# A change to a kernel

A Trainium2 kernel in raw Bass for eight cores. Each change is traced through the code before it is run; then its result is given, and at the end why.

## The inputs

From the reference program:

~~~python
kernel_name = 'mk_seq_preln_d1_jaxref_1024_6810e4'
def setup_inputs(seed: int = 0):
    np.random.seed(seed)
    _w = jnp.asarray
    def _L0_attn_setup():
        import jax, jax.numpy as jnp
        import numpy as np
        D_MODEL = 1024
        N_HEAD = 16
        HEAD_DIM = D_MODEL // N_HEAD
        LN_EPS = 1e-05
        def _split_heads(y, B, T):
            return y.reshape(B, T, N_HEAD, HEAD_DIM).transpose(1, 0, 2, 3)
        def _layernorm(y, gamma, beta):
            mu = jnp.mean(y, axis=-1, keepdims=True)
            var = jnp.mean(jnp.square(y - mu), axis=-1, keepdims=True)
            return (y - mu) * jax.lax.rsqrt(var + LN_EPS) * gamma + beta
        key = jax.random.key(seed)
        ks = jax.random.split(key, 8)
        B, T = (2, 2048)
        s = 1.0 / np.sqrt(D_MODEL)
        x = jax.random.normal(ks[0], (B, T, D_MODEL), dtype=jnp.float32)
        Wq = jax.random.uniform(ks[1], (D_MODEL, D_MODEL), jnp.float32, -s, s)
        Wk = jax.random.uniform(ks[2], (D_MODEL, D_MODEL), jnp.float32, -s, s)
        Wv = jax.random.uniform(ks[3], (D_MODEL, D_MODEL), jnp.float32, -s, s)
        Wg = jax.random.uniform(ks[4], (D_MODEL, D_MODEL), jnp.float32, -s, s)
        Wo = jax.random.uniform(ks[5], (D_MODEL, D_MODEL), jnp.float32, -s, s)
        gamma = jnp.ones((D_MODEL,), jnp.float32)
        beta = jnp.zeros((D_MODEL,), jnp.float32)
        return {'x': x, 'Wq': Wq, 'Wk': Wk, 'Wv': Wv, 'Wg': Wg, 'Wo': Wo, 'gamma': gamma, 'beta': beta}
    _L0_attn_in = _L0_attn_setup()
    def _L0_ffn_setup():
        import jax, jax.numpy as jnp
        import numpy as np
        DIM = 1024
        HIDDEN = 3072
        SCALE = 1.0 / 127.0
        def _dequant(w_int, dtype):
            return w_int.astype(dtype) * jnp.asarray(SCALE, dtype)
        key = jax.random.key(seed)
        k_x, k_g, k_u, k_d = jax.random.split(key, 4)
        x = jax.random.normal(k_x, (4, 2048, DIM), dtype=jnp.float32)
        w_gate = jax.random.randint(k_g, (HIDDEN, DIM), -127, 128, dtype=jnp.int32)
        w_up = jax.random.randint(k_u, (HIDDEN, DIM), -127, 128, dtype=jnp.int32)
        w_down = jax.random.randint(k_d, (DIM, HIDDEN), -127, 128, dtype=jnp.int32)
        return {'x': x, 'w_gate': w_gate, 'w_up': w_up, 'w_down': w_down}
    _L0_ffn_in = _L0_ffn_setup()
    _d = {
        "L0_attn_x": _L0_attn_in["x"],
        "L0_attn_Wq": _L0_attn_in["Wq"],
        "L0_attn_Wk": _L0_attn_in["Wk"],
        "L0_attn_Wv": _L0_attn_in["Wv"],
        "L0_attn_Wg": _L0_attn_in["Wg"],
        "L0_attn_Wo": _L0_attn_in["Wo"],
        "L0_attn_gamma": _L0_attn_in["gamma"],
        "L0_attn_beta": _L0_attn_in["beta"],
        "L0_ffn_w_gate": _L0_ffn_in["w_gate"],
        "L0_ffn_w_up": _L0_ffn_in["w_up"],
        "L0_ffn_w_down": _L0_ffn_in["w_down"],
    }
    _x0 = _d["L0_attn_x"]
    _d["L0_attn_x"] = jax.random.normal(jax.random.fold_in(jax.random.key(seed), 1), (1, 16384, 1024), dtype=_x0.dtype)
    del _x0
    return _d
~~~

## The kernel

This version passes the check below. Parts that the changes do not touch are left out, as marked.

~~~python
import numpy as np
import concourse.bass as bass
import concourse.mybir as mybir
from concourse.bass_utils import run_bass_kernel_spmd
F32 = mybir.dt.float32
BF16 = mybir.dt.bfloat16
I32 = mybir.dt.int32
AF = mybir.ActivationFunctionType
ALU = mybir.AluOpType
NCORES = 8
D = 1024
C = 64
TILE = 128
T_OWN = 2048
WU = 256
T_ALL = T_OWN + WU
HID = 3072
NHC = HID // TILE
SCL = 1.0 / 127.0
EPS = 1e-5
NW = 18
NT = [2, 4, 4, 4, 4]
TB = [0, 2, 6, 10, 14]
NG = 5
V_RING = 7
NS = 6
NKT = 2
F_EARLY = 6
def group_of(w):
    return 0 if w < 2 else 1 + (w - 2) // 4
def place(w):
    return w if w < 2 else (w - 2) % 4
def projections(g):
    a, n = TB[g], NT[g]
    out = []
    values = [(a + i, hf) for i in range(n) for hf in range(2)]
    for p in range(8):
        out.append(("G", g, p))
        if p not in (2, 3) or g == NG - 1:
            out += [("V", *v) for v in values[0:1]]
            del values[0:1]
        if p:
            out.append(("L", g, p - 1))
    out += [("L", g, 7), ("ec", g)]
    out += [("K", g, p) for p in range(8)]
    if g:
        out += [("Q", g, p) for p in range(8)]
    out += [("V", *v) for v in values]
    return out
def hidden_order():
    early = [(hc, t4) for h3 in range(0, F_EARLY, 3) for t4 in range(2) for hc in range(h3, h3 + 3)]
    early += [(hc, 2) for hc in range(F_EARLY)]
    late = [(hc, 3) for hc in (*range(2, F_EARLY), 0, 1)]
    rest = [(hc, t4) for hc in range(F_EARLY, NHC) for t4 in range(4)]
    return early, late, rest
def order():
    out = []
    tiles = ("G", "V", "K", "Q", "F", "KT")
    def take(queue, n):
        got = []
        while queue and n:
            got.append(queue.pop(0))
            n -= got[-1][0] in tiles
        while queue and queue[0][0] not in tiles and not n:
            got.append(queue.pop(0))
        return got
    out += [("ln1", 0), ("ln1", 1), ("warm", 30, 7), ("n1", 0), ("T", 0, -2)]
    for w in range(1, NS):
        out += [("warm", 7 if w == 1 else 5, 7), ("n1", w)]
        out += [("ln1", w + 1)] * (w + 1 < NS) + [("T", w, -2)]
    gates = [(g, p) for hf in range(2) for g in range(2) for p in range(4 * hf, 4 * hf + 4)]
    for i, u in enumerate(gates):
        out += [("G", *u)] + [("L", *gates[i - 1])] * (i > 0)
    values = [("V", w, hf) for w in range(NS) for hf in range(2)]
    out += take(values, 1) + [("L", *gates[-1]), ("ec", 0), ("ec", 1)] + take(values, 4)
    out += [("ln1", 6), ("n1", 6)] + take(values, 3) + [("ln1", 7), ("n1", 7)] + values
    out += [("K", 0, p) for p in range(8)] + [("KT", 0, -1), ("KT", 1, -1)]
    for p in range(8):
        out.append(("K", 1, p))
        if p in (0, 2):
            out.append(("T", 6 + p // 2, -2))
        elif p in (3, 5):
            out += [("ln1", 8 + p // 5), ("n1", 8 + p // 5)]
    rest = [("Q", 1, p) for p in range(8)]
    out += [("A", 0), ("vs", 2)] + take(rest, 1) + [("T", 8, -2), ("ln1", 10), ("n1", 10), ("wo",), ("xr", 2), ("xr", 3)] + take(rest, 2)
    out += [("A", 1)] + take(rest, 1) + [("KT", 2, -2)]
    for j in range(4):
        out += take(rest, 1) + [("wm", j)] * (j < 2)
    out += [("T", 9, -2), ("wm", 2), ("wm", 3)]
    early, late, last = hidden_order()
    weights = {12: (0, 1), 13: (2, 3), 14: (4, 5)}
    rows = {12: (0, 1, 2, 3), 13: (4, 5, 6, 7), 14: (8, 9)}
    for g in range(1, NG):
        if g + 1 < NG:
            queue = projections(g + 1)
            if g + 1 == NG - 1:
                queue += [("F", *early[0], "g"), ("F", *early[0], "u")]
            counts = [(3, 2, 1, 0, 2)] * 4
        else:
            queue = [("F", hc, t4, k) for hc, t4 in early[1:] for k in "gu"]
            counts = [(3, 3, 0, 0, 1)] * 4
        for i in range(4):
            w = TB[g] + i
            n = counts[i]
            out.append(("A", w))
            out += [("wgu", hc, w) for hc in weights.get(w, ())]
            out += take(queue, 1)
            if w == 2:
                out += [("wm", 4), ("wm", 5)]
            if w + 1 < NW:
                out.append(("KT", w + 1, w))
            out += take(queue, n[0] - 1)
            out.append(("B", w))
            if w == 2:
                out += [("wm", 6), ("wm", 7)]
            out += [("x2t", r) for r in rows.get(w, ())]
            out += take(queue, 1)
            out += [("Y", w, w), ("ry", w)]
            out += take(queue, 1)
            if w >= 3:
                out.append(("X2", w - 1, w))
            out += take(queue, n[1] - 2)
            if w + 9 < NW:
                out.append(("ln1", w + 9))
            out += take(queue, n[2])
            if w + 9 < NW:
                out.append(("n1", w + 9))
            out.append(("C", w))
            out += take(queue, n[3])
            out.append(("ln2", w))
            out += take(queue, 2 if w == NW - 1 else 1)
            if w + 8 < NW:
                out.append(("T", w + 8, w))
            out += take(queue, n[4] - 1)
            out.append(("n2", w))
            if w + 2 < NW:
                out.append(("xr", w + 2))
        out += queue
    out.append(("X2", NW - 1, NW - 1))
    out += [("F", hc, t4, k) for hc, t4 in late for k in "gu"]
    for i, (hc, t4) in enumerate(last):
        if t4 == 0:
            out.append(("wgu", hc))
        out += [("F", hc, t4, "g"), ("F", hc, t4, "u")]
        if t4 == 2 and hc % 2 == 0 and 3 <= hc // 2 < 11:
            out.append(("wd", hc // 2 - 3))
    out += [("rs", 0), ("rs", 1)]
    for ts in range(16):
        out += [("D", ts, 0), ("D", ts, 1)]
        if ts + 2 < 16:
            out.append(("rs", ts + 2))
    return out
class Own:
    def __init__(self, sem):
        self.n = {}
        self.last = (sem, 0)
    def saw(self, sem, n=None):
        self.n[sem.name] = n or self.n.get(sem.name, 0) + 1
        self.last = (sem, self.n[sem.name])
def build_program():
    nc = bass.Bass("TRN2", target_bir_lowering=False)
    xs = nc.dram_tensor("xs", [T_ALL, D], F32, kind="ExternalInput")
    wqT = nc.dram_tensor("wqT", [D, D], F32, kind="ExternalInput")
    wkT = nc.dram_tensor("wkT", [D, D], F32, kind="ExternalInput")
    wvT = nc.dram_tensor("wvT", [D, D], F32, kind="ExternalInput")
    wgT = nc.dram_tensor("wgT", [2 * TILE, 8 * 512], F32, kind="ExternalInput")
    woT = nc.dram_tensor("woT", [D, D], F32, kind="ExternalInput")
    gamT = nc.dram_tensor("gamT", [TILE, 8], F32, kind="ExternalInput")
    betT = nc.dram_tensor("betT", [TILE, 8], F32, kind="ExternalInput")
    wgi = nc.dram_tensor("wgi", [HID, D], I32, kind="ExternalInput")
    wui = nc.dram_tensor("wui", [HID, D], I32, kind="ExternalInput")
    wdi = nc.dram_tensor("wdi", [HID, D], I32, kind="ExternalInput")
    out = nc.dram_tensor("out", [T_OWN, D], F32, kind="ExternalOutput")
    x2d = nc.dram_tensor("x2d", [T_OWN, D], F32)
    a2d = nc.dram_tensor("a2d", [10 * TILE, D], BF16)
    tri = np.triu(np.ones((C, C), np.float32))
    maskt = nc.inline_tensor(np.tile(tri, (2, 8)), "mask_rep")
    squares = [np.eye(TILE, dtype=np.float32), np.ones((TILE, TILE), np.float32)]
    sqt = nc.inline_tensor(np.concatenate(squares, 1), "squares")
    KB = 1024
    BASE = 16512
    def at(name, cols, dtype, kb):
        return nc.alloc_sbuf_tensor_at(name, [TILE, cols], dtype, offset=int(BASE + kb * KB))
    s_wg = at("s_wg", 8 * D, BF16, 0)
    s_wk = at("s_wk", 8 * D, BF16, 16)
    s_wq = at("s_wq", 8 * D, BF16, 32)
    s_wv = at("s_wv", 8 * D, BF16, 48)
    s_wo = at("s_wo", 8 * D, BF16, 64)
    s_xT = [at(f"s_xT{i}", 4096, BF16, 80 + 8 * i) for i in range(2)]
    s_q = [at(f"s_q{i}", 4096, BF16, 96 + 8 * i) for i in range(2)]
    s_k = [at(f"s_k{i}", 4096, BF16, 112 + 8 * i) for i in range(2)]
    s_V = [at(f"s_V{i}", D, BF16, 128 + 2 * i) for i in range(V_RING)]
    s_VS = [at(f"s_VS{i}", D, BF16, 142 + 2 * i) for i in range(2)]
    s_km = [at(f"s_km{i}", D, BF16, 146 + 2 * i) for i in range(2)]
    s_x = [at(f"s_x{i}", D, F32, 150 + 4 * i) for i in range(2)]
    s_xn = [at(f"s_xn{i}", D, BF16, 158 + 2 * i) for i in range(2)]
    s_e = [at(f"s_e{i}", 512, F32, kb) for i, kb in enumerate((162, 164, 166))]
    s_S = [at(f"s_S{i}", 512, BF16, 168 + i) for i in range(2)]
    s_P = [at(f"s_P{i}", D, BF16, 170 + 2 * i) for i in range(2)]
    s_y = at("s_y", D, BF16, 174)
    s_yT = at("s_yT", D, BF16, 176)
    s_h = [at(f"s_h{i}", 512, BF16, 180 + i) for i in range(3)]
    s_ht = at("s_ht", 512, F32, 183)
    s_xr = [at(f"s_xr{i}", D, F32, 185 + 4 * i) for i in range(2)]
    s_a2 = [at(f"s_a2{i}", D, BF16, 193 + 2 * i) for i in range(2)]
    s_mask = at("s_mask", 512, BF16, 197)
    s_bw = at("s_bw", D, BF16, 198)
    s_ec = [at(f"s_ec{i}", 64, F32, 200 + 0.25 * i) for i in range(2)]
    s_c = at("s_c", 2 * TILE, BF16, 202.25)
    c_id, c_ones = s_c[:, 0:TILE], s_c[:, TILE:2 * TILE]
    s_on = at("s_on", 512, BF16, 178)
    s_eps = at("s_eps", 1, F32, 202)
    s_gam = at("s_gam", 8, F32, 201)
    s_bet = at("s_bet", 8, F32, 201.0625)
    s_st = [at(f"s_st{i}", 32, F32, 201.125 + 0.125 * i) for i in range(6)]
    s_gb = at("s_gb", D, BF16, 170)
    s_gm = at("s_gm", D, F32, 193)
    s_xs = [s_x[0], s_x[1], s_xr[0], s_xr[1], at("s_xs4", D, F32, 170), at("s_xs5", D, F32, 174)]
    s_x2T = [at(f"s_x2T{i}", 4096, BF16, kb) for i, kb in enumerate((0, 8, 48, 56))]
    s_wgu = [at(f"s_wgu{i}", 2048, BF16, kb) for i, kb in enumerate((16, 20, 24, 28, 162, 158))]
    hff_kb = [32, 36, 40, 44, 88, 92]
    hff_kb += [kb for kb in range(64, 144, 4) if kb not in hff_kb]
    s_hff = [at(f"s_hff{i}", 2048, BF16, hff_kb[i]) for i in range(NHC)]
    s_wd = at("s_wd", NHC * D, BF16, 144)
    s_x2 = [at(f"s_x2{i}", D, F32, 192 + 4 * i) for i in range(2)]
    s_act = [at(f"s_act{i}", 512, F32, 203 + 2 * i) for i in range(2)]
    s_aT = [at(f"s_aT{i}", D, BF16, 203 + 2 * i) for i in range(2)]
    p_ring = [nc.alloc_psum_tensor(f"p_r{i}", [TILE, 512], F32) for i in range(4)]
    p_b = [nc.alloc_psum_tensor(f"p_b{i}", [TILE, 512], F32) for i in range(2)]
    p_s = [nc.alloc_psum_tensor(f"p_s{i}", [TILE, 512], F32) for i in range(2)]
    S = nc.alloc_semaphore
    w_in = {n: S(f"w_{n}") for n in ("wg0", "wg1", "wk", "wv", "wq", "wo", "sq", "c")}
    x_in = [S(f"x_in{i}") for i in range(NS)]
    gm_in, bw_in = S("gm_in"), S("bw_in")
    xr_in = [S(f"xr_in{i}") for i in range(2)]
    x2_out = [S(f"x2_out{i}") for i in range(2)]
    a2_out = [S(f"a2_out{i}") for i in range(2)]
    x2t_in = [S(f"x2t_in{i}") for i in range(3)]
    wgu_in = [S(f"wgu_in{i}") for i in range(6)]
    wd_in = S("wd_in")
    rs_in = [S(f"rs_in{i}") for i in range(2)]
    o_out = [S(f"o_out{i}") for i in range(2)]
    pe_g, pe_v, pe_k, pe_q = S("pe_g"), S("pe_v"), S("pe_k"), S("pe_q")
    pe_wo, pe_qk, pe_st, pe_y = S("pe_wo"), S("pe_qk"), S("pe_st"), S("pe_y")
    pe_t, pe_kt, pe_ty, pe_t2 = S("pe_t"), S("pe_kt"), S("pe_ty"), S("pe_t2")
    pe_o, pe_f, pe_d = S("pe_o"), S("pe_f"), S("pe_d")
    a_e, a_S, a_E, a_v, a_y, a_si = S("a_e"), S("a_S"), S("a_E"), S("a_v"), S("a_y"), S("a_si")
    a_r1 = S("a_r1")
    a_xn, a_a2, a_m, a_ry = S("a_xn"), S("a_a2"), S("a_m"), S("a_ry")
    v_m, v_s1, v_k, v_q, v_ec = S("v_m"), S("v_s1"), S("v_k"), S("v_q"), S("v_ec")
    v_bw, v_wo, v_mask, v_add, v_h = S("v_bw"), S("v_wo"), S("v_mask"), S("v_add"), S("v_h")
    v_xn, v_c, v_v = S("v_xn"), S("v_c"), S("v_v")
    tx, tk, ty, t2 = S("tx"), S("tk"), S("ty"), S("t2")
    v_yv, v_gm = S("v_yv"), S("v_gm")
    v_ys, v_o, v_s2, v_hff, v_res = S("v_ys"), S("v_o"), S("v_s2"), S("v_hff"), S("v_res")
    g_vs, g_xb, g_gb = S("g_vs"), S("g_xb"), S("g_gb")
    steps = order()
    RING = {"T": 1, "KT": 1, "Y": 1, "X2": 1, "G": 1, "V": 1, "K": 1, "Q": 1, "F": 1, "D": 1, "C": 2, "wo": 2}
    p_ring = p_ring + p_b + p_s
    bank = {}
    n_ring = 0
    n_banks = 8
    for st in steps:
        if st == ("A", 0):
            n_ring, n_banks = 0, 4
        for i in range(RING.get(st[0], 0)):
            bank[(*st, i)] = n_ring % n_banks
            n_ring += 1
    f_at = {}
    for st in steps:
        if st[0] == "F" and st[3] == "g":
            f_at[st[1:3]] = len(f_at)
    n_of = {}
# ... lines 274 to 278 left out
    def decays(g):
        return 1 + max(n_of[(g, p)] for p in range(8))
    def real(w):
        return w - 2
    def by_scalar(kind, at_w):
        if at_w < 0:
            return at_w == -2
        return kind == "Y" if at_w >= TB[-1] else place(at_w) >= 2
    def values_in(e, w):
        if w < NS:
            e.wait_ge(v_v, 2 * (w + 1))
        else:
            e.wait_ge(a_v, 2 * (w - NS + 1))
    def as_turned(b):
        return p_ring[b][:].bitcast(BF16)
    def xt_of(w):
        g, wl = group_of(w), place(w)
        return s_xT[g % 2][:].rearrange("p (j q c) -> p j q c", j=8, q=4)[:, :, wl, :]
    def rows_free(e, w):
        g = group_of(w)
        if g >= 2:
            e.wait_ge(pe_v, 2 * TB[g - 1])
            e.wait_ge(pe_k, 8 * (g - 1))
            e.wait_ge(pe_q, 8 * (g - 2))
    def x2t_of(r):
        return s_x2T[r // 4][:].rearrange("p (j q c) -> p j q c", j=8, q=4)[:, :, r % 4, :]
    def st_of(w):
        return s_st[w if w < NS else w % 2]
    def wgu_of(hc):
        return (4 + hc, 1) if hc < 2 else ((hc - 2) % 4, (hc - 2) // 4 + 1)
    def rows_of(w):
        if w < NS:
            return s_xs[w], x_in[w], 16
        return s_x[w % 2], x_in[w % 2], 16 * ((w - NS) // 2 + 2)
    def centre(e, j, sem):
        for hf in range(2):
            part = s_wo[:, D * j + 512 * hf:D * j + 512 * (hf + 1)]
            e.scalar_tensor_tensor(part, part, s_gam[:, j:j + 1], s_gm[:, 512 * hf:512 * (hf + 1)],
                                   ALU.mult, ALU.subtract).then_inc(sem, 1)
    def attention_over(e):
        e.wait_ge(pe_o, 32)
        e.wait_ge(a_a2, 16)
        e.wait_ge(x2_out[0], 16 * 8)
        e.wait_ge(x2_out[1], 16 * 8)
        e.wait_ge(t2, 16)
    def tensor_program(t):
        busy = [None] * 8
        def ring(key):
            b = bank[key]
            if busy[b] is not None:
                t.wait_ge(*busy[b])
            return b
        for st in steps:
            kind = st[0]
            if kind == "warm":
                t.wait_ge(v_m, 1)
                for _ in range(st[1]):
                    t.matmul(p_ring[st[2]][:], s_h[0][:, 0:TILE], s_h[0][:], start=True, stop=True)
            elif kind == "T":
                w = st[1]
                if w == 0:
                    t.wait_ge(w_in["sq"], 16)
                t.wait_ge(*((v_xn, w + 1) if w < NS else (a_xn, w - NS + 1)))
                b = ring((*st, 0))
                for q in range(8):
# ... lines 344 to 391 left out
            elif kind == "V":
# ... lines 393 to 401 left out
                mm.then_inc(pe_v, 1)
                busy[b] = (v_v, 2 * w + hf + 1) if w < NS else (a_v, 2 * (w - NS) + hf + 1)
            elif kind in ("K", "Q"):
                g, p = st[1:]
# ... lines 406 to 531 left out
    def vector_program(v):
        own = Own(v_m)
        def moments(src, st, sem):
            for hf in range(2):
                v.bn_stats(st[:, 6 * hf:6 * hf + 6], src[:, 512 * hf:512 * (hf + 1)]).then_inc(v_m, 1)
                own.saw(v_m)
            v.wait_ge(*own.last)
            v.bn_aggr(st[:, 12:14], st[:, 0:12]).then_inc(v_m, 1)
            own.saw(v_m)
            v.wait_ge(*own.last)
            v.tensor_scalar(st[:, 15:16], st[:, 12:13], -1.0, None, ALU.mult).then_inc(sem, 1)
            own.saw(sem)
# ... lines 544 to 552 left out
        for st in steps:
            kind = st[0]
            if kind == "ln1":
                w = st[1]
                x, sem, n = rows_of(w)
                v.wait_ge(sem, n)
                if w >= NS:
                    v.wait_ge(*((v_xn, w - NS + 1) if w < NS + 2 else (a_xn, w - NS - 1)))
                moments(x, st_of(w), v_s1)
            elif kind == "n1" and st[1] < NS:
                w = st[1]
                sm = s_st[w]
                v.wait_ge(a_r1, w + 1)
                if w >= 2:
                    v.wait_ge(pe_t, w - 1)
                v.tensor_scalar(s_xn[w % 2][:], s_xs[w][:], sm[:, 12:13], sm[:, 14:15],
                                ALU.subtract, ALU.mult).then_inc(v_xn, 1)
                own.saw(v_xn)
# ... lines 571 to 601 left out
            elif kind == "L":
# ... lines 603 to 610 left out
                own.saw(v_c)
            elif kind == "V" and st[1] < NS:
                w, hf = st[1:]
                v.wait_ge(pe_v, 2 * w + hf + 1)
# ... lines 615 to 727 left out
                own.saw(v_res)
    def scalar_program(s):
        own = Own(a_m)
        def roots(sm, sem):
            s.activation(sm[:, 16:17], sm[:, 13:14], AF.Ln, bias=s_eps[:]).then_inc(a_m, 1)
            own.saw(a_m)
            s.wait_ge(*own.last)
            s.activation(sm[:, 14:15], sm[:, 16:17], AF.Exp, scale=-0.5).then_inc(sem, 1)
            own.saw(sem)
        def normed(dst, src, sm, free, sem):
            roots(sm, a_m)
            s.wait_ge(*own.last)
            s.activation(sm[:, 17:18], sm[:, 15:16], AF.Copy, scale=sm[:, 14:15]).then_inc(a_m, 1)
            own.saw(a_m)
            s.wait_ge(*own.last)
            if free is not None:
                s.wait_ge(*free)
            s.activation(dst[:], src[:], AF.Identity, scale=sm[:, 14:15], bias=sm[:, 17:18]).then_inc(sem, 1)
            own.saw(sem)
        s.wait_ge(v_m, 2)
        s.activation(s_st[5][:, 16:17], s_eps[:], AF.Ln).then_inc(a_m, 1)
        own.saw(a_m)
        for st in steps:
            kind = st[0]
            if kind == "G":
                n = n_of[st[1:]]
                nt = NT[st[1]] * TILE
                s.wait_ge(pe_g, n + 1)
                if n >= 3:
                    s.wait_ge(a_E, 2 * (n - 2))
                s.activation(s_e[n % 3][:, 0:nt], p_ring[bank[(*st, 0)]][:, 0:nt], AF.Exp, scale=-1.0).then_inc(a_e, 1)
                s.wait_ge(a_e, n + 1)
                if n >= 2:
                    s.wait_ge(v_c, n - 1)
                s.activation(s_S[n % 2][:, 0:nt], s_e[n % 3][:, 0:nt], AF.Ln, bias=1.0).then_inc(a_S, 1)
            elif kind == "ln1" and st[1] < NS:
                w = st[1]
                s.wait_ge(v_s1, w + 1)
                roots(s_st[w], a_r1)
            elif kind == "n1" and st[1] >= NS:
                w = st[1]
                s.wait_ge(v_s1, w + 1)
                normed(s_xn[w % 2], s_x[w % 2], s_st[w % 2], (pe_t, w - 1), a_xn)
            elif kind == "ry":
                r = st[1] - 2
                s.wait_ge(v_yv, r + 1)
                roots(s_st[2 + r % 2], a_ry)
            elif kind == "n2":
                w = st[1]
                r = w - 2
                s.wait_ge(v_s2, r + 1)
                if r < 2:
                    free = (v_wo, 16)
                else:
                    free = (pe_t2, r - 1)
                normed(s_a2[w % 2], s_xr[w % 2], s_st[4 + w % 2], free, a_a2)
            elif kind == "L":
                g, p = st[1:]
                n = n_of[(g, p)]
                nt = NT[g] * TILE
                s.wait_ge(v_c, n + 1)
                if g >= 2 and p == 0:
                    if g > 2:
                        s.wait_ge(pe_y, real(TB[g - 1]))
                    else:
                        s.wait_ge(pe_st, 4)
                cum = s_e[n % 3][:, 0:nt]
                s.activation(s_q[g % 2][:, 512 * p:512 * p + nt], cum, AF.Exp, scale=-1.0).then_inc(a_E, 1)
                s.activation(s_k[g % 2][:].rearrange("p (w q t) -> p w q t", q=8, t=TILE)[:, 0:NT[g], p, :],
                             cum.rearrange("p (w t) -> p w t", t=TILE), AF.Exp, scale=1.0).then_inc(a_E, 1)
            elif kind == "V" and st[1] >= NS:
                w, hf = st[1:]
                s.wait_ge(pe_v, 2 * w + hf + 1)
                if w >= V_RING and hf == 0:
                    s.wait_ge(pe_st, 2 * (w - V_RING + 1))
                    if w - V_RING >= 2:
                        s.wait_ge(pe_y, real(w - V_RING) + 1)
                        s.wait_ge(g_vs, 2 * (real(w - V_RING) + 1))
                s.activation(s_V[w % V_RING][:, 512 * hf:512 * (hf + 1)], p_ring[bank[(*st, 0)]][:],
                             AF.Copy).then_inc(a_v, 1)
            elif kind == "B":
                w = st[1]
                r = w - 2
                if r:
                    s.wait_ge(pe_ty, r)
                s.wait_ge(pe_y, r + 1)
                for hp in range(2):
                    s.activation(s_y[:].rearrange("p (q e o) -> p q e o", q=8, o=C)[:, :, hp, :],
                                 p_b[hp][:].rearrange("p (q o) -> p q o", o=C), AF.Copy).then_inc(a_y, 1)
            elif kind == "T" and by_scalar(*st[::2]):
                w = st[1]
                s.wait_ge(pe_t, w + 1)
                rows_free(s, w)
                s.activation(xt_of(w), as_turned(bank[(*st, 0)]).rearrange("p (j c) -> p j c", j=8),
                                 AF.Copy).then_inc(tx, 1)
            elif kind == "KT" and by_scalar(*st[::2]):
                w = st[1]
                s.wait_ge(pe_kt, w + 1)
                if w >= 2:
                    s.wait_ge(pe_st, 2 * (w - 1))
                s.activation(s_km[w % 2][:], as_turned(bank[(*st, 0)]), AF.Copy).then_inc(tk, 1)
            elif kind == "Y" and by_scalar(*st[::2]):
                r = st[1] - 2
                s.wait_ge(pe_ty, r + 1)
                if r:
                    s.wait_ge(pe_o, 2 * r)
                s.activation(s_yT[:], as_turned(bank[(*st, 0)]), AF.Copy).then_inc(ty, 1)
            elif kind == "X2" and by_scalar(*st[::2]):
                r = st[1] - 2
                s.wait_ge(pe_t2, r + 1)
                if r < 10:
                    if r >= 2:
                        s.wait_ge(a2_out[r % 2], 16 * (r // 2))
                    s.activation(s_aT[r % 2][:], as_turned(bank[(*st, 0)]), AF.Copy).then_inc(t2, 1)
                else:
                    s.wait_ge(pe_v, 2 * NW)
                    s.activation(x2t_of(r), as_turned(bank[(*st, 0)]).rearrange("p (j c) -> p j c", j=8),
                                 AF.Copy).then_inc(t2, 1)
            elif kind == "F" and st[3] == "g":
                hc, t4 = st[1:3]
                i = f_at[(hc, t4)]
                s.wait_ge(pe_f, 2 * i + 1)
                if i == 0:
                    s.wait_ge(a2_out[0], 16 * 5)
                    s.wait_ge(a2_out[1], 16 * 5)
                if i >= 2:
                    s.wait_ge(v_hff, i - 1)
                s.activation(s_act[i % 2][:], p_ring[bank[(*st, 0)]][:], AF.Silu, scale=SCL).then_inc(a_si, 1)
    def sync_program(sy):
        def load_x(w):
            x, sem, n = rows_of(w)
            if w >= NS:
                sy.wait_ge(*((v_xn, w - NS + 1) if w < NS + 2 else (a_xn, w - NS - 1)))
            sy.dma_start(out=x[:], in_=xs.ap()[TILE * w:TILE * (w + 1), :]).then_inc(sem, 16)
        load_x(0)
        load_x(1)
        for st in steps:
            kind = st[0]
            if kind == "n1" and NS - 2 <= st[1] < NS:
                sy.wait_ge(v_xn, st[1] + 1)
                load_x(st[1] + 2)
            elif kind == "n1" and st[1] >= NS:
                w = st[1]
                if w + 2 < NW:
                    load_x(w + 2)
            elif kind == "wo":
                sy.wait_ge(v_gm, 2)
                sy.dma_start(out=s_gm[64:128, :], in_=s_gm[0:64, :]).then_inc(gm_in, 16)
                sy.wait_ge(v_bw, 2)
                sy.dma_start(out=s_bw[0:64, :], in_=s_bw[64:128, :]).then_inc(bw_in, 16)
            elif kind == "xr":
                w = st[1]
                r = w - 2
                if r < 2:
                    sy.wait_ge(v_xn, w + 1)
                else:
                    sy.wait_ge(x2_out[w % 2], 16 * (r // 2))
                    sy.wait_ge(a_a2, r - 1)
                sy.dma_start(out=s_xr[w % 2][:], in_=xs.ap()[TILE * w:TILE * (w + 1), :]).then_inc(xr_in[w % 2], 16)
            elif kind == "ln2":
                w = st[1]
                r = w - 2
                sy.wait_ge(v_o, 2 * (r + 1))
                sy.dma_start(out=x2d.ap()[TILE * r:TILE * (r + 1), :], in_=s_xr[w % 2][:]).then_inc(x2_out[w % 2], 16)
            elif kind == "X2" and st[1] < 12:
                r = st[1] - 2
                sy.wait_ge(t2, r + 1)
                sy.dma_start(out=a2d.ap()[TILE * r:TILE * (r + 1), :], in_=s_aT[r % 2][:]).then_inc(a2_out[r % 2], 16)
            elif kind == "x2t":
                r = st[1]
                if r < 8:
                    sy.wait_ge(pe_g, 8 * NG)
                else:
                    sy.wait_ge(pe_v, 2 * NW)
                sy.wait_ge(a2_out[r % 2], 16 * (r // 2 + 1))
                sy.dma_start(out=x2t_of(r), in_=a2d.ap()[TILE * r:TILE * (r + 1), :].rearrange(
                    "p (j c) -> p j c", j=8)).then_inc(x2t_in[r // 4], 16)
            elif kind == "rs":
                ts = st[1]
                if ts == 0:
                    attention_over(sy)
                if ts >= 2:
                    sy.wait_ge(o_out[ts % 2], 16 * (ts // 2))
                sy.dma_start(out=s_x2[ts % 2][:], in_=x2d.ap()[TILE * ts:TILE * (ts + 1), :]).then_inc(rs_in[ts % 2], 16)
            elif kind == "D" and st[1] == 15:
                ts, hf = st[1:]
                sy.wait_ge(v_res, 2 * ts + hf + 1)
                sy.dma_start(out=out.ap()[TILE * ts:TILE * (ts + 1), 512 * hf:512 * (hf + 1)],
                             in_=s_x2[ts % 2][:, 512 * hf:512 * (hf + 1)]).then_inc(o_out[ts % 2], 16)
            elif kind == "D" and st[2] == 1:
                ts = st[1]
                sy.wait_ge(v_res, 2 * (ts + 1))
                sy.dma_start(out=out.ap()[TILE * ts:TILE * (ts + 1), :], in_=s_x2[ts % 2][:]).then_inc(o_out[ts % 2], 16)
        sy.wait_ge(o_out[0], 16 * 8)
        sy.wait_ge(o_out[1], 16 * 9)
    def gpsimd_program(g_):
        def load_w(s_w, w, sem):
            g_.dma_start(out=s_w[:].rearrange("p (i e) -> p i e", i=8),
                         in_=w.ap().rearrange("(i p) e -> p i e", p=TILE)).then_inc(sem, 16)
        g_.dma_start(out=s_c[:], in_=sqt.ap()).then_inc(w_in["sq"], 16)
        for w in range(2, NS):
            g_.dma_start(out=s_xs[w][:], in_=xs.ap()[TILE * w:TILE * (w + 1), :]).then_inc(x_in[w], 16)
        for hf in range(2):
            g_.dma_start(out=s_wg[:, 4096 * hf:4096 * (hf + 1)],
                         in_=wgT.ap()[TILE * hf:TILE * (hf + 1), :]).then_inc(w_in[f"wg{hf}"], 16)
        g_.dma_start(out=s_mask[:], in_=maskt.ap()).then_inc(w_in["c"], 16)
        g_.dma_start(out=s_gam[:], in_=gamT.ap()).then_inc(w_in["c"], 16)
        g_.dma_start(out=s_bet[:], in_=betT.ap()).then_inc(w_in["c"], 16)
        load_w(s_wv, wvT, w_in["wv"])
        load_w(s_wk, wkT, w_in["wk"])
        load_w(s_wq, wqT, w_in["wq"])
        load_w(s_wo, woT, w_in["wo"])
        own = Own(g_vs)
        def swap_v(w):
            r = w - 2
            values_in(g_, w)
            if r >= 2:
                g_.wait_ge(pe_y, r - 1)
            for par in range(2):
                if own.last[1]:
                    g_.wait_ge(*own.last)
                g_.tensor_copy(s_VS[w % 2][64 * par:64 * (par + 1), :],
                               s_V[w % V_RING][64 * (1 - par):64 * (2 - par), :]).then_inc(g_vs, 1)
                own.saw(g_vs)
        g_.wait_ge(w_in["c"], 16 * 3)
        g_.wait_ge(w_in["sq"], 16)
        g_.wait_ge(v_xn, NS - 1)
        for j in range(8):
            for i, (col, sc) in enumerate(((s_gam, 1.0 / D), (s_bet, 1.0))):
                at_b = TILE * j + 64 * i
                ins = g_.tensor_scalar(s_gb[:, at_b:at_b + 64], c_ones[:, 0:64], col[:, j:j + 1], sc,
                                       ALU.mult, ALU.mult)
        ins.then_inc(g_gb, 1)
        own.saw(g_gb)
        for st in steps:
            kind = st[0]
            if kind == "vs":
                swap_v(st[1])
            elif kind == "A" and 2 <= st[1] < NW - 1:
                swap_v(st[1] + 1)
            elif kind == "xr":
                w = st[1]
                r = w - 2
                g_.wait_ge(xr_in[w % 2], 16 * (r // 2 + 1))
                if r == 0:
                    g_.wait_ge(bw_in, 16)
                if own.last[1]:
                    g_.wait_ge(*own.last)
                g_.tensor_tensor(s_xr[w % 2][:], s_xr[w % 2][:], s_bw[:], ALU.add).then_inc(g_xb, 1)
                own.saw(g_xb)
            elif kind == "wgu":
                hc = st[1]
                slot = wgu_of(hc)[0]
                if hc < F_EARLY:
                    g_.wait_ge(pe_ty, st[2] - 1)
                if hc == 0:
                    g_.wait_ge(pe_g, 8 * NG)
                    g_.wait_ge(a_E, 16 * NG)
                elif hc == 2:
                    g_.wait_ge(pe_k, 8 * NG)
                elif hc >= F_EARLY:
                    g_.wait_ge(pe_f, 2 * (max(f_at[(hc - 4, t4)] for t4 in range(4)) + 1))
                for at_w, w in ((0, wgi), (D, wui)):
                    g_.dma_start(out=s_wgu[slot][:, at_w:at_w + D],
                                 in_=w.ap()[TILE * hc:TILE * (hc + 1), :]).then_inc(wgu_in[slot], 16)
            elif kind == "wd":
                i = st[1]
                if i == 0:
                    attention_over(g_)
                g_.dma_start(
                    out=s_wd[:, 3 * D * i:3 * D * (i + 1)].rearrange("p (hc d) -> p hc d", hc=3),
                    in_=wdi.ap()[3 * TILE * i:3 * TILE * (i + 1), :].rearrange(
                        "(hc p) d -> p hc d", p=TILE)).then_inc(wd_in, 16)
    with nc.Block() as block:
        @block.tensor
        def _(t):
            tensor_program(t)
        @block.vector
        def _(v):
            vector_program(v)
        @block.scalar
        def _(s):
            scalar_program(s)
        @block.sync
        def _(sy):
            sync_program(sy)
        @block.gpsimd
        def _(g_):
            gpsimd_program(g_)
    return nc
def _shard_inputs(inputs):
    x = np.asarray(inputs["L0_attn_x"], np.float32).reshape(16384, D)
    wqT = np.ascontiguousarray(np.asarray(inputs["L0_attn_Wq"], np.float32).T)
    wkT = np.ascontiguousarray(np.asarray(inputs["L0_attn_Wk"], np.float32).T)
    wvT = np.ascontiguousarray(np.asarray(inputs["L0_attn_Wv"], np.float32).T)
    wgT = np.asarray(inputs["L0_attn_Wg"], np.float32).T.reshape(8, TILE, 2, 512)
    wgT = np.ascontiguousarray(wgT.transpose(2, 1, 0, 3)).reshape(2 * TILE, 8 * 512)
    woT = np.ascontiguousarray(np.asarray(inputs["L0_attn_Wo"], np.float32).T)
    gamT = np.ascontiguousarray(
        np.asarray(inputs["L0_attn_gamma"], np.float32).reshape(8, TILE).T)
    betT = np.ascontiguousarray(
        np.asarray(inputs["L0_attn_beta"], np.float32).reshape(8, TILE).T)
    wgi, wui = (
        np.ascontiguousarray(np.asarray(inputs[f"L0_ffn_w_{n}"], np.int32).reshape(NHC, TILE, 8, TILE)
                             .transpose(0, 3, 2, 1)).reshape(HID, D) for n in ("gate", "up"))
    wdi = np.ascontiguousarray(np.asarray(inputs["L0_ffn_w_down"], np.int32).T)
    in_maps = []
    for c in range(NCORES):
        lo = c * T_OWN
        if c == 0:
            xsl = np.concatenate([np.zeros((WU, D), np.float32), x[0:T_OWN]], 0)
        else:
            xsl = np.ascontiguousarray(x[lo - WU:lo + T_OWN])
        in_maps.append(dict(xs=xsl, wqT=wqT, wkT=wkT, wvT=wvT, wgT=wgT, woT=woT,
                            gamT=gamT, betT=betT, wgi=wgi, wui=wui, wdi=wdi))
    return in_maps
def kernel(**inputs):
    in_maps = _shard_inputs(inputs)
    nc = build_program()
    res = run_bass_kernel_spmd(nc, in_maps, core_ids=list(range(NCORES)))
    outs = [np.asarray(res.results[c]["out"]) for c in range(NCORES)]
    full = np.concatenate(outs, axis=0).reshape(1, 16384, D)
    return full.astype(np.float32)
~~~

## The check

Each version is built for the chip and then run in the instruction-level simulator with its race detector on. The run must end, and the outputs must be finite and agree with the reference within bounds. A version can fail by a data race, a semaphore race, a deadlock, NaN or inf, wrong values, a read of memory that it has not written, or a refusal by the build. The simulator fills memory that was never written with NaN and refuses most reads of bytes that still belong to an earlier tile.

## Change 1, to the kernel above

~~~diff
--- before.py
+++ after.py
@@ -65,12 +65,14 @@
             got.append(queue.pop(0))
         return got
     out += [("ln1", 0), ("ln1", 1), ("warm", 30, 7), ("n1", 0), ("T", 0, -2)]
-    for w in range(1, NS):
-        out += [("warm", 7 if w == 1 else 5, 7), ("n1", w)]
-        out += [("ln1", w + 1)] * (w + 1 < NS) + [("T", w, -2)]
-    gates = [(g, p) for hf in range(2) for g in range(2) for p in range(4 * hf, 4 * hf + 4)]
-    for i, u in enumerate(gates):
-        out += [("G", *u)] + [("L", *gates[i - 1])] * (i > 0)
+    out += [("warm", 7, 7), ("n1", 1), ("T", 1, -2), ("warm", 4, 7)]
+    gates = [(0, p) for p in range(4)]
+    gates += [(1, p) for p in range(4)] + [(0, p) for p in range(4, 8)] + [(1, p) for p in range(4, 8)]
+    out += [("G", 0, 0), ("G", 0, 1), ("L", 0, 0), ("ln1", 2), ("G", 0, 2), ("L", 0, 1), ("n1", 2)]
+    out += [("ln1", 3), ("G", 0, 3), ("L", 0, 2), ("T", 2, -2), ("n1", 3), ("ln1", 4), ("warm", 5, 7)]
+    out += [("T", 3, -2), ("n1", 4), ("ln1", 5), ("warm", 5, 7), ("T", 4, -2), ("n1", 5), ("warm", 5, 7), ("T", 5, -2)]
+    for i in range(4, 16):
+        out += [("G", *gates[i]), ("L", *gates[i - 1])]
     values = [("V", w, hf) for w in range(NS) for hf in range(2)]
     out += take(values, 1) + [("L", *gates[-1]), ("ec", 0), ("ec", 1)] + take(values, 4)
     out += [("ln1", 6), ("n1", 6)] + take(values, 3) + [("ln1", 7), ("n1", 7)] + values
@@ -925,11 +927,11 @@
             g_.dma_start(out=s_w[:].rearrange("p (i e) -> p i e", i=8),
                          in_=w.ap().rearrange("(i p) e -> p i e", p=TILE)).then_inc(sem, 16)
         g_.dma_start(out=s_c[:], in_=sqt.ap()).then_inc(w_in["sq"], 16)
-        for w in range(2, NS):
-            g_.dma_start(out=s_xs[w][:], in_=xs.ap()[TILE * w:TILE * (w + 1), :]).then_inc(x_in[w], 16)
         for hf in range(2):
             g_.dma_start(out=s_wg[:, 4096 * hf:4096 * (hf + 1)],
                          in_=wgT.ap()[TILE * hf:TILE * (hf + 1), :]).then_inc(w_in[f"wg{hf}"], 16)
+            for w in range(2, NS if hf == 0 else 2):
+                g_.dma_start(out=s_xs[w][:], in_=xs.ap()[TILE * w:TILE * (w + 1), :]).then_inc(x_in[w], 16)
         g_.dma_start(out=s_mask[:], in_=maskt.ap()).then_inc(w_in["c"], 16)
         g_.dma_start(out=s_gam[:], in_=gamT.ap()).then_inc(w_in["c"], 16)
         g_.dma_start(out=s_bet[:], in_=betT.ap()).then_inc(w_in["c"], 16)
~~~

### Trace

1. The diff by hunk.
 - `order()`, opening: the loop over `w` in 1..5 and the loop over 16 gates are replaced by hand-written steps. G(0,0..3) and L(0,0..2) now stand among ln1/n1/T of tiles 2 to 5, and the warm counts change. This touches the ring bank numbering, `n_of` order, s_st, s_xs, s_xn, s_e, s_S and the counts of pe_t, v_xn, a_r1, v_s1, pe_g, a_e, v_c and a_E.
 - `gpsimd_program`: the first half of s_wg is loaded before x tiles 2 to 5, and the second half after them. Semaphores wg0, wg1 and x_in[2..5] are touched.

2. Is every step still issued once? ln1: 0, 1, then 2, 3, 4, 5. n1: 0, 1, 2, 3, 4, 5. T: 0, 1, 2, 3, 4, 5. G: (0,0), (0,1), (0,2), (0,3), then gates[4..15] = (1,0..3), (0,4..7), (1,4..7). L: (0,0), (0,1), (0,2), then gates[3]=(0,3) up to gates[14], and the unchanged `("L", *gates[-1])` gives (1,7). That makes 16 of each. Gate order equals the old list: hf=0 g=0 p 0-3, g=1 p 0-3, hf=1 g=0 p 4-7, g=1 p 4-7. The numbering n is unchanged if it counts G steps in order (its lines are left out), and the code's `n_of[st[1:]]` use fits that.

3. Ring banks. Before A(0) the ring has 8 banks, and warm writes bank 7 without calling `ring`. New order: T0=0, T1=1, G00=2, G01=3, G02=4, G03=5, T2=6, T3=7, T4=0, T5=1, G10=2, and so on. Old order: T0..T5 = 0..5, G from 6 and 7.
 In the new order, bank 7 is taken by T3. The step text is `("T", 2, -2), ("n1", 3), ("ln1", 4), ("warm", 5, 7)`, then `("T", 3, -2), ("n1", 4), ("ln1", 5), ("warm", 5, 7), ("T", 4, -2), ("n1", 5), ("warm", 5, 7), ("T", 5, -2)`.
 So after T3 has written its transpose into bank 7, ten warm matmuls follow into `p_ring[7]`.

4. Is index 7 the same bank? `p_ring = p_ring + p_b + p_s` has 8 entries, and index 7 is p_s[1]. `bank` starts at `n_ring, n_banks = 0, 8`. RING gives T 1 and G 1; ln1, n1, warm and L give 0. Recount of ring users before T3: T0 (0), T1 (1), G00 (2), G01 (3), G02 (4), G03 (5), T2 (6), T3 (7). The list text confirms it: `("G", 0, 3), ("L", 0, 2), ("T", 2, -2)` precedes `("T", 3, -2)`. T3 is in bank 7.

5. Does anything hold the warm matmuls until T3 has been evacuated? The warm branch waits only on `t.wait_ge(v_m, 1)`, then issues `t.matmul(p_ring[st[2]][:], ..., start=True, stop=True)` over the full 512 columns. It does not consult `busy`. The T3 evacuation is a copy of `as_turned(bank)`, all 1024 bf16 columns, on either VectorE or ScalarE. `by_scalar("T", -2)` returns True since `at_w == -2`, so ScalarE performs it: `s.wait_ge(pe_t, w + 1)` then an `activation` reading the bank. The reader waits for the transposes; the warm matmuls do not wait for the reader.
 After T3 the tensor queue holds warm×5 next. Could an intervening wait cover it? n1 and ln1 are not tensor steps. So the five matmuls are issued directly behind T3's transposes, with no wait on tx.

6. Could other ordering close this? The tensor engine's next real wait is in T4: v_xn ≥ 5, then bank 0's busy. That comes after the first five warms. The ScalarE read of bank 7 starts only after pe_t reaches 4, which T3's last transpose raises; the first warm matmul follows that transpose immediately on the tensor queue. So the write and the read of bank 7 meet unordered, in the same quadrants. The Trainium skill's PSUM page says any two engines on one bank and quadrant at once raise a collision, with no arbitration by the chip. Besides, a start=True matmul overwrites the transpose data with products of s_h[0], so the xT of tile 3 would be wrong if the warms finish first.

7. In the old order, what used bank 7? Gates began at bank 6, after all warm steps: G00=6, G01=7. The last warm preceded T5, so warms came before any ring user of bank 7. The old code therefore met no such overlap, and the new placement breaks that property.

8. Remaining places. The first two warm steps, `("warm", 7, 7)` and `("warm", 4, 7)`, precede any user of bank 7. The third, `("warm", 5, 7)` after T2, is before T3, so bank 7 is not yet in use. The fourth and fifth follow T3 and are the suspect ones.

9. Deadlock from the interleaving. Vector: L(0,0) sits before ln1(2), so VectorE takes G(0,0)'s chain first; its inputs are s_S[0] from ScalarE after G(0,0), issued in the same order. G(0,0) needs T0 and T1, both earlier, and wg0, which is now loaded first. NT[0]=2, so group 0 uses tiles 0 and 1 only. n1(w) on VectorE waits `a_r1 ≥ w+1`; ScalarE's ln1(w) step precedes. n1(2) waits `pe_t ≥ 1`, T0. n1(3) waits pe_t ≥ 2, n1(4) pe_t ≥ 3 (T2, before), n1(5) pe_t ≥ 4 (T3, before). T4 needs bank 0's release by tx for T0, long done. No cycle appears in the printed lines.

10. Buffers. `s_e[n % 3]` with `n >= 3` waits `a_E ≥ 2*(n-2)`: G(0,3) n=3 needs a_E ≥ 2, L(0,0), already earlier on ScalarE. s_S for n=2 waits `v_c ≥ 1`, L(0,0) on VectorE, before. s_e at 162-167 KB, s_S at 168-169, s_q at 96 and s_k at 112 do not overlap s_xs4 (170-173) or s_xs5 (174-177). s_x, s_xr and s_xn lie elsewhere too. This closes.

11. Gpsimd hunk. For hf=0 the inner range is 2..5; for hf=1 it is range(2, 2), empty. Each x tile is loaded once with its own semaphore. s_wg's two halves keep their semaphores, and no destination is shared with earlier data. This closes.

12. Forecast. The fault sits at bank 7: T3's ScalarE evacuation against the warm matmuls that follow T3 with no wait between them. It holds on every schedule, since the tensor queue has nothing to stop on there. The race detector should report two unordered accesses to one PSUM bank before any wrong value reaches an output.

Verdict before the run: it fails with a data race (chance of passing: 4 in 100).

### Result

The version failed with a data race.

~~~text
PsumBankConflict: PSUM bank conflict (core 0): Activation READ(p_s1) and the earlier PE WRITE(p_s1) both use PSUM bank 7, partitions 0-31, and nothing orders them: the earlier instruction is PE instruction #115 and engine Activation is only synchronized with PE instructions through #110.
Prior Instruction I-278 :  PE Matmult out=[dt.float32@p_s1_set:[[512, 128], [1, 512]]] in=[dt.bfloat16@s_h0_78_set:[[512, 128], [1, 512]], dt.bfloat16@s_h0_78_set:[[512, 128], [1, 128]]] start_tensor_calc=True stop_tensor_calc=True tile_size=(128, 128) tile_position=(0, 0) 
Current Instruction I-9113 : ACT Activation out=[dt.bfloat16@s_xT1_49_set+128:[[4096, 128], [512, 8], [1, 128]]] in=[dt.bfloat16@p_s1_set:[[1024, 128], [1, 1024]], 0, 1, 0] func=ActivationFunctionType.Copy  update:S[tx]++1
~~~

## Trying a fix

Step 5 found this: PE #115 is the last of the five warm matmuls after T3, whose transposes reach #110, and the Activation READ(p_s1) is T3's evacuation. The warm branch must honour `busy`, as `ring` does; a wait there covers every warm step and keeps the new order.

~~~diff
--- before.py
+++ after.py
@@ -335,4 +335,6 @@
             if kind == "warm":
                 t.wait_ge(v_m, 1)
+                if busy[st[2]] is not None:
+                    t.wait_ge(*busy[st[2]])
                 for _ in range(st[1]):
                     t.matmul(p_ring[st[2]][:], s_h[0][:, 0:TILE], s_h[0][:], start=True, stop=True)
~~~

Before T3, `busy[7]` is None and nothing changes. After it, the warm matmuls wait for the release that T3 likely records, `tx` at 4. ScalarE's copy needs only `pe_t` at 4 and steps that precede the warm ones, so no cycle forms. No bank number or count moves. The remaining risk is in left-out lines: the `busy` entry of a T step, and the waits of G and L, now met earlier. Chance of passing: 86 in 100.

The patched version passed the check.

The run bears out the cause and the forecast; the patched version was not run on a chip. The wait cures the fault: matmuls of `warm` behind T3 cannot touch bank 7 before its recorded release. It keeps every warm matmul and the new order, but gives up their overlap with T3's copy. That `busy[7]` holds T3's `tx` count was a guess at left-out lines. Moving those warms to an already released bank was another choice.

## Why change 1 failed

The Trainium skill's PSUM page decides it: two engines must not be in one bank and quadrant at once, and the chip raises an error without arbitrating. Before the change, placement alone protected the unguarded warm branch: T3 sat in bank 3, and every warm step came before G(0,1) took bank 7. A chip is exposed to real harm (not run).

The trace in hindsight. The forecast was right. Steps 3 to 6 decided it.

Step 8 is false in "The first two warm steps, `("warm", 7, 7)` and `("warm", 4, 7)`": the list begins with `("warm", 30, 7)`, so those are the second and third of six. The one after T2 is the fourth, and the two after T3 are the fifth and sixth. The finding is unaffected.

Step 2's gate numbering and step 9's wait on wg0 and the release of bank 0 rest partly on left-out lines. The patched version keeps the interleaving and the moved loads, and its pass settles the deadlock, buffer and load doubts of steps 9 to 11 in the simulator.

To carry over. When a step order that feeds a round-robin PSUM bank count is rearranged, renumber the banks and check every write with a hard-coded bank, such as a warm-up matmul, against the evacuation of whatever tile now holds that bank.
